# A change to a kernel

A Trainium2 kernel in raw Bass. Each change is traced through the code before it is run; then its result is given, and at the end why.

## The inputs

From the reference program:

~~~python
kernel_name = 'mk_xattn_seq_d2_seqx_r8_2ecdf2'
~~~

The reference program's inputs, by name, type and shape:

~~~text
x: float32 [64, 128, 128]
ctx_1024: float32 [64, 77, 128]
mask_Bx1xSxS2_ff0: float32 [64, 1, 128, 77]
mask_1x1xSxS2_ff0: float32 [1, 1, 128, 77]
mask_1xSxS2_bk1: bool [1, 128, 77]
L0_xattn_ln1_w: float32 [128]
L0_xattn_ln2_w: float32 [128]
L0_xattn_Wq: float32 [128, 1024]
L0_xattn_Wk: float32 [128, 256]
L0_xattn_Wv: float32 [128, 256]
L0_xattn_Wo: float32 [1024, 128]
L0_xattn_Wgate: float32 [128, 512]
L0_xattn_Wup: float32 [128, 512]
L0_xattn_Wdown: float32 [512, 128]
L1_xattn_position_encoding: float32 [1, 512, 128]
L1_xattn_content_bias: float32 [16, 64]
L1_xattn_position_bias: float32 [16, 64]
L1_xattn_segment_encoding: float32 [2, 16, 64]
L1_xattn_segment_bias: float32 [16, 64]
L1_xattn_Wq: float32 [128, 16, 64]
L1_xattn_Wk: float32 [128, 16, 64]
L1_xattn_Wv: float32 [128, 16, 64]
L1_xattn_Wr: float32 [128, 16, 64]
L1_xattn_Wo: float32 [128, 16, 64]
L1_xattn_ln1_gamma: float32 [128]
L1_xattn_ln1_beta: float32 [128]
L1_xattn_W1: float32 [128, 512]
L1_xattn_b1: float32 [512]
L1_xattn_W2: float32 [512, 128]
L1_xattn_b2: float32 [128]
L1_xattn_ln2_gamma: float32 [128]
L1_xattn_ln2_beta: float32 [128]
~~~

## The kernel

This version passes the check below. Parts that the changes do not touch are left out, as marked.

~~~python
from contextlib import ExitStack
import concourse.bass as bass
from concourse import mybir
F32 = mybir.dt.float32
U8 = mybir.dt.uint8
ALU = mybir.AluOpType
ACT = mybir.ActivationFunctionType
AX = mybir.AxisListType
B, S, C, H = 64, 128, 77, 128
NH, D = 16, 64
CC = NH // 2
GKV = 4
FF = 512
FC = FF // 128
J = S + C - 1
CW1 = C + 1
VW = D + 1
# ... lines 18 to 23 left out
def at_least(eng, sem, value):
    if isinstance(value, int) and value <= 0:
        return
    eng.wait_ge(sem, value)
def upto_last(count):
    return min(count, B) if isinstance(count, int) else count
# ... lines 30 to 35 left out
def by_pairs(eng, first, end, step):
    with eng.Fori(first // 2, end // 2) as half:
        for k in range(2):
            step(2 * half + (first % 2 + k), (first + k) % 2)
# ... lines 40 to 43 left out
def layer0(nc, d, x1T, ident, ps, halfneg):
    with ExitStack() as ctx:
# ... lines 46 to 53 left out
        wd = sb("wd", [128, FC, H])
# ... lines 55 to 57 left out
        XC = [sb(f"XC{p}", [128, 2, H]) for p in range(2)]
        XT = [sb(f"XT{p}", [128, S]) for p in range(2)]
        CT = [sb(f"CT{p}", [128, C]) for p in range(2)]
# ... lines 61 to 65 left out
        rstd = [sb(f"rstd{p}", [128, 2]) for p in range(2)]
# ... lines 67 to 70 left out
        VA = [sb(f"VA{p}", [C, GKV, VW]) for p in range(2)]
        QA = sb("QA", [128, NH, D])
        QB = sb("QB", [128, NH, D])
        QT = sb("QT", [128, CC, S])
# ... lines 75 to 81 left out
        XP = sb("XP", [128, H])
# ... lines 83 to 90 left out
        HT = sb("HT", [128, FC, S])
# ... lines 92 to 99 left out
        q_parts, q_roped, k_parts, k_roped = sem("q_parts"), sem("q_roped"), sem("k_parts"), sem("k_roped")
        qt_ready, kt_ready, qt_out, kt_out = sem("qt_ready"), sem("kt_ready"), sem("qt_out"), sem("kt_out")
        s_ready, s_masked, s_max, s_centred, p_ready = (sem(n) for n in ("s_ready", "s_masked", "s_max", "s_centred", "p_ready"))
        pt_ready, pt_out, pt_out_v = sem("pt_ready"), sem("pt_out"), sem("pt_out_v")
        pv_ready, sum_inv, a_ready = sem("pv_ready"), sem("sum_inv"), sem("a_ready")
        at_ready, at_out, wo_ready, xp_ready = sem("at_ready"), sem("at_out"), sem("wo_ready"), sem("xp_ready")
        sq2_ready, mean2_ready, rstd2_ready, hn_ready = (sem(n) for n in ("sq2_ready", "mean2_ready", "rstd2_ready", "hn_ready"))
        hnt_ready, hnt_out, gate_ready, up_ready = (sem(n) for n in ("hnt_ready", "hnt_out", "gate_ready", "up_ready"))
        tanh_ready, silu_ready, ht_ready = sem("tanh_ready"), sem("silu_ready"), sem("ht_ready")
        down_ready, x1t_out = sem("down_ready"), sem("x1t_out")
# ... lines 110 to 112 left out
        def _(sp):
            def load(b, p):
# ... lines 115 to 120 left out
                sp.dma_start(XT[p][:, :], d["xT"][b, :, :]).then_inc(x_in[p], 16)
                sp.dma_start(CT[p][:, :], d["ctxT"][:, b, :]).then_inc(x_in[p], 16)
# ... lines 123 to 133 left out
            sp.dma_start(wd[:, :, :], d["wd"]).then_inc(w_in, 16)
# ... lines 135 to 140 left out
            by_pairs(sp, 2, B, both)
        @block.tensor
        def _(pe):
            def project(f, p):
                at_least(pe, x_in[p], 40 * (f - p) + 80)
                at_least(pe, s_masked, 2 * f)
                for k in range(2):
                    mm = nc.tensor.matmul(ps[:, k, :], XT[p][:, :], wq[:, k * 512:(k + 1) * 512], start=True, stop=True)
                mm.then_inc(q_ready, 1)
            def project_kv(f, p):
                at_least(pe, xp_ready, f - 1)
# ... lines 152 to 158 stand in the diff
                for g, bank in enumerate((3, 4, 5, 7)):
                    for n in range(4 * g, 4 * g + 4):
                        mm = nc.tensor.transpose(ps[0:C, bank, (n % 4) * S:(n % 4 + 1) * S], P[:, n, :], ident[:, :])
                    mm.then_inc(pt_ready, 1)
            def transpose_normed(e):
                pe.wait_ge(hn_ready, e + 1)
                nc.tensor.transpose(ps[:, 6, 0:S], HN[:, :], ident[:, :]).then_inc(hnt_ready, 1)
            def gate_up(e):
                pe.wait_ge(hnt_out, e + 1)
                for k in range(FC):
                    mm = nc.tensor.matmul(ps[:, 6, k * S:(k + 1) * S], wgu[:, k * 128:(k + 1) * 128], HNT[:, :],
                                          start=True, stop=True)
                mm.then_inc(gate_ready, 1)
                at_least(pe, pt_out_v, upto_last(e + 2))
                for k in range(FC):
                    mm = nc.tensor.matmul(ps[:, 7, k * S:(k + 1) * S], wgu[:, FF + k * 128:FF + (k + 1) * 128], HNT[:, :],
                                          start=True, stop=True)
                mm.then_inc(up_ready, 1)
            def weigh_values(m, p):
                pe.wait_ge(pt_out, 3 * (m + 1))
                pe.wait_ge(pt_out_v, m + 1)
                for k, (a, z) in enumerate(BANKS):
                    for n in range(a, z):
                        g = n // 4
# ... lines 183 to 210 stand in the diff
                                                  KT[64 * u:64 * u + 64, k, :], start=True, stop=True)
                    mm.then_inc(s_ready, 1)
            def transpose_attn(m):
                pe.wait_ge(a_ready, 3 * (m + 1))
                for k in range(2):
                    for c in range(4 * k, 4 * k + 4):
                        mm = nc.tensor.transpose(ps[:, 3 + k, (c % 4) * S:(c % 4 + 1) * S],
                                                 A[:, c * 128:(c + 1) * 128], ident[:, :])
# ... lines 219 to 227 stand in the diff
                    mm = nc.tensor.matmul(ps[:, 2, 0:H], AT[:, c, :], wo[:, c, :], start=(c == 0), stop=(c == CC - 1))
                mm.then_inc(wo_ready, 1)
            def step(t, p, front=True, mid=True, end=True):
# ... lines 231 to 252 stand in the diff
            pe.wait_ge(w_scaled, 3)
            step(-1, 1, mid=False, end=False)
            step(0, 0, end=False)
            step(1, 1)
            step(2, 0)
            by_pairs(pe, 3, B - 1, step)
# ... lines 259 to 261 left out
        def _(act):
            def kv_evict(f, p):
# ... lines 264 to 267 left out
                nc.scalar.activation(KS[:, :], ps[0:C, 2, 0:GKV * D], ACT.Copy, scale=rstd[p][0:C, 1:2])
                nc.scalar.activation(VA[p][:, :, 0:D], ps[0:C, 2, GKV * D:].rearrange("c (g d) -> c g d", g=GKV),
                                     ACT.Copy, scale=rstd[p][0:C, 1:2]).then_inc(kv_out, 1)
            def probs_evict(m):
                for g, bank in enumerate((3, 4, 5)):
# ... lines 273 to 275 left out
                    nc.scalar.copy(PT[:, 4 * g:4 * g + 4, :], ps[0:C, bank, :].rearrange("c (n q) -> c n q", n=4)).then_inc(pt_out, 1)
            def normed_evict(e):
                act.wait_ge(hnt_ready, e + 1)
                at_least(act, up_ready, e)
                nc.scalar.copy(HNT[:, :], ps[:, 6, 0:S]).then_inc(hnt_out, 1)
            def tanh(e):
# ... lines 282 to 294 stand in the diff
                    nc.scalar.activation(P[:, 8 * k:8 * k + 8, :], P[:, 8 * k:8 * k + 8, :], ACT.Exp).then_inc(p_ready, 1)
            def attn_evict(m):
                at_least(act, wo_ready, m)
                for k in range(2):
                    act.wait_ge(at_ready, 2 * m + k + 1)
# ... lines 300 to 320 stand in the diff
            step(-1, 1, mid=False, end=False)
            step(0, 0, end=False)
            step(1, 1)
            step(2, 0)
            by_pairs(act, 3, B - 1, step)
# ... lines 326 to 328 left out
        def _(dve):
            def mean_squares(f, p):
                at_least(dve, x_in[p], 40 * (f - p) + 80)
                at_least(dve, summed, f)
                nc.vector.tensor_tensor(sq[:, :, :], XC[p][:, :, :], XC[p][:, :, :], ALU.mult).then_inc(squared, 1)
                dve.wait_ge(squared, f + 1)
                nc.vector.tensor_reduce(ss[:, :], sq[:, :, :], AX.X, ALU.add).then_inc(summed, 1)
                dve.wait_ge(summed, f + 1)
                at_least(dve, rstd_ready, f)
                nc.vector.tensor_scalar(ms[:, :], ss[:, :], 1.0 / H, EPS0, ALU.mult, ALU.add).then_inc(mean_ready, 1)
            def scaled_rope(f, p):
                dve.wait_ge(rstd_ready, f + 1)
                at_least(dve, q_parts, f)
                nc.vector.tensor_scalar(rope_s[:, :], rope_q[:, :], rstd[p][:, 0:1], None, ALU.mult).then_inc(rope_s_ready, 1)
            def rope(f):
# ... lines 344 to 350 left out
                nc.vector.tensor_tensor(QB[:, :, D // 2:], q[:, :, 0:D // 2], bcast_mid(rope_s[:, D + D // 2:], NH),
                                        ALU.mult).then_inc(q_parts, 1)
            def probs_evict(m):
                dve.wait_ge(pt_ready, 4 * (m + 1))
                at_least(dve, pv_ready, m)
                nc.vector.tensor_copy(PT[:, 12:16, :], ps[0:C, 7, :].rearrange("c (n q) -> c n q", n=4)).then_inc(pt_out_v, 1)
            def silu(e):
                dve.wait_ge(tanh_ready, e + 1)
                at_least(dve, ht_ready, e)
                nc.vector.scalar_tensor_tensor(SG[:, :], TH[:, :], 1.0, ps[:, 6, :], ALU.add, ALU.mult).then_inc(silu_ready, 1)
                dve.wait_ge(silu_ready, e + 1)
                dve.wait_ge(up_ready, e + 1)
                at_least(dve, down_ready, e)
                nc.vector.tensor_tensor(HT[:, :, :].rearrange("p k q -> p (k q)"), SG[:, :], ps[:, 7, :], ALU.mult).then_inc(ht_ready, 1)
            def normalise(m):
                dve.wait_ge(pv_ready, m + 1)
                at_least(dve, a_ready, 3 * m)
                for k, (a, z) in enumerate(BANKS):
                    o = ps[:, 3 + k, 0:(z - a) * VW].rearrange("p (n d) -> p n d", d=VW)
                    nc.vector.reciprocal(RS[:, a:z].unsqueeze(2), o[:, :, D:VW]).then_inc(sum_inv, 1)
                at_least(dve, at_ready, 2 * m)
                for k, (a, z) in enumerate(BANKS):
                    o = ps[:, 3 + k, 0:(z - a) * VW].rearrange("p (n d) -> p n d", d=VW)
                    dve.wait_ge(sum_inv, 3 * m + k + 1)
                    nc.vector.tensor_tensor(A[:, a * D:z * D].rearrange("p (n d) -> p n d", d=D), o[:, :, 0:D],
                                            bcast_last(RS[:, a:z], D), ALU.mult).then_inc(a_ready, 1)
            def mask_max(f, p):
                at_least(dve, pt_ready, 4 * f)
                at_least(dve, s_centred, 2 * f)
                for k in range(2):
                    dve.wait_ge(s_ready, 2 * f + k + 1)
# ... lines 382 to 384 left out
                    nc.vector.tensor_tensor(P[:, 8 * k:8 * k + 8, :].rearrange("p (k n) c -> p k n c", k=2), sc, mk,
                                            ALU.add).then_inc(s_masked, 1)
                for k in range(2):
                    dve.wait_ge(s_masked, 2 * f + k + 1)
                    nc.vector.tensor_reduce(MX[:, 8 * k:8 * k + 8], P[:, 8 * k:8 * k + 8, :], AX.X, ALU.max).then_inc(s_max, 1)
            def residual_norm(m, p):
# ... lines 391 to 393 left out
                nc.vector.tensor_tensor(XP[:, :], ps[:, 2, 0:H], XR[p][:, :], ALU.add).then_inc(xp_ready, 1)
# ... lines 395 to 403 left out
            def step(t, p, front=True, mid=True, end=True, more=True):
                if front:
                    rope(t + 1)
                if mid:
                    probs_evict(t)
                if end:
                    silu(t - 1)
                if mid:
                    normalise(t)
                if front:
                    mask_max(t + 1, 1 - p)
                    if more:
                        mean_squares(t + 2, p)
                if mid:
                    residual_norm(t, p)
                if front and more:
                    scaled_rope(t + 2, p)
            for p in range(2):
                last = nc.vector.memset(XC[p][:, :, :], 0.0)
            last.then_inc(pads, 1)
            for p in range(2):
                last = nc.vector.memset(VA[p][:, :, :], 1.0)
# ... lines 426 to 475 left out
            def step(t, p, front=True, mid=True, more=True):
                if front:
                    rope_keys(t + 1)
                    rope_sum(t + 1)
                    centre(t + 1)
                    if more:
                        rstd_x(t + 2, p)
                if mid:
                    rstd_mlp(t)
# ... lines 485 to 494 left out
def prepare1(nc, d, t, ident, ones, ps):
    MT, GM, WT, U, DW, DC, ctxT = t["MT"], t["GM"], t["WT"], t["U"], t["DW"], t["DC"], t["ctxT"]
# ... lines 497 to 633 left out
def position_terms(nc, t, bd, x1T, ps):
    GM, WT, U = t["GM"], t["WT"], t["U"]
    with ExitStack() as ctx:
# ... lines 637 to 643 left out
        stored = [sem(f"stored{p}") for p in range(2)]
# ... lines 645 to 651 left out
            def step(k, p):
                at_least(act, g_ready, 3 * (k - 1))
                nc.scalar.copy(xq[p][:, :, :], x1T[:, :, bass.ds(2 * k, 2)].rearrange("p b s -> p s b")).then_inc(xq_ready, 1)
            loop(act, step)
        @block.tensor
        def _(pe):
            def step(k, p):
                pe.wait_ge(xq_ready, k + 1)
                at_least(pe, w_added, 3 * (k - 1))
                for g, (a, z) in enumerate(BANKS):
                    nc.tensor.matmul(ps[:, 3 * p + g, 0:(z - a) * CW1], xq[p][:, :, :].rearrange("p s b -> p (s b)"),
                                     GM[:, a:z, bass.ds(S - 2 - 2 * k, CW1)], start=True, stop=True).then_inc(g_ready, 1)
            loop(pe, step)
        @block.vector
        def _(dve):
            def step(k, p):
                at_least(dve, stored[p], 16 * (k - p))
                for g, (a, z) in enumerate(BANKS):
                    dve.wait_ge(g_ready, 3 * k + g + 1)
                    nc.vector.tensor_tensor(ev[p][:, a:z, :], ps[:, 3 * p + g, 0:(z - a) * CW1].rearrange("p (n c) -> p n c", c=CW1),
                                            WT[:, a:z, bass.ds(S - 2 - 2 * k, CW1)], ALU.add).then_inc(w_added, 1)
            loop(dve, step)
        @block.gpsimd
        def _(pool):
            def step(k, p):
                pool.wait_ge(w_added, 3 * k + 3)
                nc.gpsimd.tensor_tensor(ev[p][:, :, :], ev[p][:, :, :], U[:, :, :], ALU.add).then_inc(u_added, 1)
            loop(pool, step)
        @block.sync
        def _(sp):
            def step(k, p):
                dma_after(sp, u_added, k + 1)
                for s in range(2):
                    sp.dma_start(bd[:, 2 * k + s, :], ev[p][64 * s:64 * s + 64, :, :].rearrange("b n c -> b (n c)")).then_inc(stored[p], 16)
            loop(sp, step)
            for p in range(2):
                sp.wait_ge(stored[p], 32 * (S // 4))
def layer1(nc, d, t, bd, out, x1T, ident, ps, halfneg):
    MT, DW, DC, ctxT = t["MT"], t["DW"], t["DC"], t["ctxT"]
    with ExitStack() as ctx:
# ... lines 692 to 695 left out
        wv = sb("wv", [128, NH * D])
# ... lines 697 to 700 left out
        rows = sb("rows", [128, 5, H])
# ... lines 702 to 704 left out
        XT = [sb(f"XT{p}", [128, S]) for p in range(2)]
        CT = [sb(f"CT{p}", [128, C]) for p in range(2)]
        BD = [sb(f"BD{p}", [128, NH, CW1]) for p in range(2)]
        DS = sb("DS", [128, NH])
        T = sb("T", [128, NH, C])
        Z = sb("Z", [128, NH, 2, C])
        X1 = [sb(f"X1{p}", [128, H]) for p in range(2)]
        VA = [sb(f"VA{p}", [C, NH, VW]) for p in range(2)]
# ... lines 713 to 718 left out
        Y = sb("Y", [128, 2, H])
        st = sb("st", [128, 2, 6])
        mv = sb("mv", [128, 2, 2])
        ve = sb("ve", [128, 2])
        rs = sb("rs", [128, 2])
        NRM = sb("NRM", [128, 2, H])
        Z1 = sb("Z1", [128, H])
        ZB = sb("ZB", [128, H])
        ZT = sb("ZT", [128, S])
        HT = sb("HT", [128, FC, S])
        OUT = [sb(f"OUT{p}", [128, H]) for p in range(2)]
        w_in, pads = sem("w_in"), sem("pads")
        bd_in = [sem(f"bd_in{p}") for p in range(2)]
# ... lines 732 to 739 stand in the diff
        @block.sync
        def _(sp):
            def load(b, p):
# ... lines 743 to 749 left out
            for tile, n in ((wv, "wv1"), (w1, "w1"), (b1, "b1"), (seg8, "seg"), (nm, "cmask")):
# ... lines 751 to 753 left out
            sp.dma_start(rows[:, :, :], d["rows"].partition_broadcast(128)).then_inc(w_in, 16)
            def step(b, p):
                load(b, p)
                store(b - 2, p)
            def store(b, p):
                dma_after(sp, e["out_ready"], b + 1)
                sp.dma_start(out[b, :, :], OUT[p][:, :]).then_inc(stored[p], 16)
            by_pairs(sp, 2, B, step)
            store(B - 2, 0)
            store(B - 1, 1)
            for p in range(2):
                sp.wait_ge(stored[p], 16 * (B // 2))
        @block.tensor
# ... lines 767 to 772 stand in the diff
            def fold_context(f, part):
                if part == 0:
                    at_least(pe, e["s_added"], 3 * f)
                for k in range(3):
                    if part == 1:
                        pe.wait_ge(e["z_out"], 3 * f + k + 1)
# ... lines 779 to 783 left out
                    mm.then_inc(e["z_ready"], 1)
            def transpose_probs(m):
# ... lines 786 to 792 stand in the diff
                        mm = nc.tensor.transpose(ps[0:C, bank, (n % 4) * S:(n % 4 + 1) * S], P[:, n, :], ident[:, :])
                    mm.then_inc(e["pt_ready"], 1)
            def transpose_normed(b):
                pe.wait_ge(e["z1_ready"], b + 1)
                nc.tensor.transpose(ps[:, 6, 0:S], Z1[:, :], ident[:, :]).then_inc(e["zt_ready"], 1)
            def up(b):
                pe.wait_ge(e["zt_out"], b + 1)
                for k in range(FC):
                    mm = nc.tensor.matmul(ps[:, 6, k * S:(k + 1) * S], w1[:, k * 128:(k + 1) * 128], ZT[:, :], start=True, stop=True)
                mm.then_inc(e["h_ready"], 1)
            def weigh_values(m, p):
                pe.wait_ge(e["pt_out"], 3 * (m + 1))
                pe.wait_ge(e["pt_out_v"], m + 1)
                for k, (a, z) in enumerate(BANKS):
                    for n in range(a, z):
                        mm = nc.tensor.matmul(ps[:, 3 + k, (n - a) * VW:(n - a + 1) * VW], PT[:, n, :], VA[p][:, n, :],
# ... lines 809 to 821 stand in the diff
                    pe.wait_ge(e["z_out"], 3 * f + 6)
                else:
                    pe.wait_ge(e["s_added"], 3 * f)
                for k, (a, z) in enumerate(BANKS):
                    nc.tensor.matmul(ps[:, k, 0:(z - a) * C], XT[p][:, :], Z[:, a:z, p, :],
                                     start=True, stop=True).then_inc(e["s_ready"], 1)
            def transpose_attn(m):
                pe.wait_ge(e["a_ready"], 3 * (m + 1))
                for k in range(2):
                    for c in range(4 * k, 4 * k + 4):
                        mm = nc.tensor.transpose(ps[:, 3 + k, (c % 4) * S:(c % 4 + 1) * S], A[:, c * 128:(c + 1) * 128], ident[:, :])
                    mm.then_inc(e["at_ready"], 1)
            def down(b):
                pe.wait_ge(e["ht_out"], b + 1)
                for k in range(FC):
                    mm = nc.tensor.matmul(ps[:, 5, 0:H], HT[:, k, :], w2[:, k, :], start=(k == 0), stop=(k == FC - 1))
# ... lines 838 to 850 stand in the diff
                    transpose_probs(t)
                if front and p == 1:
                    fold_context(t + 1, 1)
                if end:
                    transpose_normed(t - 1)
                    up(t - 1)
# ... lines 857 to 864 stand in the diff
                    down(t - 1)
# ... lines 866 to 876 stand in the diff
        def _(act):
            def fetch(f, p):
                at_least(act, e["s_ready"], 3 * (f - 1))
                nc.scalar.copy(XT[p][:, :], x1T[:, f, :])
                nc.scalar.copy(CT[p][:, :], ctxT[:, f, :]).then_inc(e["xt_ready"], 1)
            def fold_evict(f, part):
                if part == 0:
                    at_least(act, e["s_ready"], 3 * f)
                for k in range(3 * part, 3 * part + 3):
                    a, z = Z_HEADS[k]
                    act.wait_ge(e["z_ready"], 3 * f + k + 1)
                    nc.scalar.copy(Z[:, a:z, :, :].rearrange("p n b c -> p (n b c)"), ps[:, k % 3, 0:(z - a) * 2 * C]) \
                        .then_inc(e["z_out"], 1)
            def probs_evict(m):
                for g, bank in enumerate((3, 4, 5)):
# ... lines 892 to 894 left out
                    nc.scalar.copy(PT[:, 4 * g:4 * g + 4, :], ps[0:C, bank, :].rearrange("c (n q) -> c n q", n=4)).then_inc(e["pt_out"], 1)
            def normed_evict(b):
                act.wait_ge(e["zt_ready"], b + 1)
                at_least(act, e["h_ready"], b)
                nc.scalar.copy(ZT[:, :], ps[:, 6, 0:S]).then_inc(e["zt_out"], 1)
            def relu(b):
                act.wait_ge(e["h_ready"], b + 1)
                at_least(act, e["down_ready"], b)
                for k in range(FC):
                    last = nc.scalar.activation(HT[:, k, :], ps[:, 6, k * S:(k + 1) * S], ACT.Relu, bias=b1[:, k:k + 1])
                last.then_inc(e["ht_out"], 1)
            def values_evict(f, p):
# ... lines 907 to 913 stand in the diff
                    nc.scalar.activation(P[:, a:z, :], P[:, a:z, :], ACT.Exp).then_inc(e["p_ready"], 1)
            def attn_evict(m):
                at_least(act, e["wo_ready"], m)
                for k in range(2):
# ... lines 918 to 925 stand in the diff
                    fold_evict(t + 1, 1)
# ... lines 927 to 939 stand in the diff
            fetch(0, 0)
            step(-1, 1, mid=False, end=False)
            step(0, 0, end=False)
            step(1, 1)
            step(2, 0)
            by_pairs(act, 3, B - 3, step)
            step(B - 3, 1)
            step(B - 2, 0, more=False)
            step(B - 1, 1, front=False)
            step(B, 0, front=False, mid=False)
        @block.vector
        def _(dve):
            def segment_diff(f, p):
                dve.wait_ge(e["dd_ready"], f + 1)
                at_least(dve, e["t_seg"], f)
                nc.vector.tensor_tensor(DS[:, :], ps[:, 7, 0:NH], DC[:, :], ALU.add)
                at_least(dve, e["y_ready"], f - 1)
                nc.vector.tensor_copy(X1[p][:, :], ps[:, 7, 128:256]).then_inc(e["ds_ready"], 1)
            def probs_evict(m):
                dve.wait_ge(e["pt_ready"], 4 * (m + 1))
                at_least(dve, e["pv_ready"], m)
                nc.vector.tensor_copy(PT[:, 12:16, :], ps[0:C, 7, :].rearrange("c (n q) -> c n q", n=4)).then_inc(e["pt_out_v"], 1)
            def normalise(m):
                dve.wait_ge(e["pv_ready"], m + 1)
                at_least(dve, e["a_ready"], 3 * m)
                for k, (a, z) in enumerate(BANKS):
                    o = ps[:, 3 + k, 0:(z - a) * VW].rearrange("p (n d) -> p n d", d=VW)
                    nc.vector.reciprocal(RS[:, a:z].unsqueeze(2), o[:, :, D:VW]).then_inc(e["sum_inv"], 1)
                at_least(dve, e["at_ready"], 2 * m)
                for k, (a, z) in enumerate(BANKS):
                    o = ps[:, 3 + k, 0:(z - a) * VW].rearrange("p (n d) -> p n d", d=VW)
                    dve.wait_ge(e["sum_inv"], 3 * m + k + 1)
                    nc.vector.tensor_tensor(A[:, a * D:z * D].rearrange("p (n d) -> p n d", d=D), o[:, :, 0:D],
                                            bcast_last(RS[:, a:z], D), ALU.mult).then_inc(e["a_ready"], 1)
            def add_max(f):
# ... lines 975 to 977 left out
                for k, (a, z) in enumerate(BANKS):
                    dve.wait_ge(e["s_ready"], 3 * f + k + 1)
                    nc.vector.tensor_tensor(P[:, a:z, :], ps[:, k, 0:(z - a) * C].rearrange("p (n c) -> p n c", c=C),
                                            T[:, a:z, :], ALU.add).then_inc(e["s_added"], 1)
                for k, (a, z) in enumerate(BANKS):
                    dve.wait_ge(e["s_added"], 3 * f + k + 1)
                    nc.vector.tensor_reduce(MX[:, a:z], P[:, a:z, :], AX.X, ALU.max).then_inc(e["s_max"], 1)
# ... lines 985 to 991 stand in the diff
                nc.vector.bn_stats(st[:, k, :], Y[:, k, :]).then_inc(stat, 1)
                dve.wait_ge(stat, 2 * b + 1)
                dve.nop(nofuse=True)
# ... lines 995 to 1037 stand in the diff
        def _(pool):
            def terms(f, p):
                pool.wait_ge(e["ds_ready"], f + 1)
                at_least(pool, e["s_added"], 3 * f)
                nc.gpsimd.tensor_tensor(T[:, :, :], bcast_mid(seg[:, :], NH), bcast_last(DS[:, :], C), ALU.mult).then_inc(e["t_seg"], 1)
                pool.wait_ge(e["t_seg"], f + 1)
                nc.gpsimd.tensor_tensor(T[:, :, :], T[:, :, :], bcast_mid(nm[:, :], NH), ALU.add).then_inc(e["t_mask"], 1)
# ... lines 1045 to 1085 stand in the diff
            return ctx.enter_context(nc.sbuf_tensor(name, shape, dt))
        ps = ctx.enter_context(nc.psum_tensor("ps", [128, 8, BANK], F32))
        bd = nc.dram_tensor("bd_scratch", [B, S, NH * CW1], F32, kind="Internal").ap()
        ident = sb("ident", [128, 128])
        ones = sb("ones", [128, 128])
        halfneg = sb("halfneg", [128, 2])
        x1T = sb("x1T", [128, B, S])
        c_in = ctx.enter_context(nc.semaphore("c_in"))
        with nc.Block() as block:
            @block.sync
            def _(sp):
                sp.dma_start(ident[:, :], d["ident"]).then_inc(c_in, 16)
# ... lines 1098 to 1104 left out
        with nc.sbuf_tensor("GM", [128, NH, J], F32) as GM, nc.sbuf_tensor("WT", [128, NH, J], F32) as WT, \
                nc.sbuf_tensor("U", [128, NH, CW1], F32) as U:
# ... lines 1107 to 1162 left out
~~~

## The check

Each version is built for the chip and then run in the instruction-level simulator with its race detector on. The run must end, and the outputs must be finite and agree with the reference within bounds. A version can fail by a data race, a semaphore race, a deadlock, NaN or inf, wrong values, a read of memory that it has not written, or a refusal by the build. The simulator fills memory that was never written with NaN and refuses most reads of bytes that still belong to an earlier tile. The race detector takes semaphore waits and drains, with what follows from them, as order. Queue order serves between TensorE's matmuls and transposes, except in the row-tile case below; on another engine it does not order a compute instruction's write after an earlier compute instruction's read, whatever the distance. It also counts as data races, when nothing orders them, two engines on one PSUM bank and 32-partition quadrant, reads included; two matmuls from different row tiles of one tiling mode into one bank and quadrant; and two Pool instructions in which different Q7 cores both read or both write the same 16 partitions, the cores being counted from each operand's start partition. A wait on an engine's compute instruction covers its earlier compute instructions. Most reads of SBUF or PSUM bytes last written under another tensor's name are refused, padding included.

## Change 1, to the kernel above

~~~diff
--- before.py
+++ after.py
@@ -152,7 +152,6 @@
                 nc.tensor.matmul(ps[0:C, 2, :], CT[p][:, :], wkv[:, :], start=True, stop=True).then_inc(kv_ready, 1)
             def transpose_probs(m):
                 at_least(pe, at_out, 2 * m)
-                at_least(pe, x1t_out, m - 1)
                 at_least(pe, a_ready, 3 * m)
                 at_least(pe, s_masked, 2 * (m + 1))
                 pe.wait_ge(p_ready, 2 * (m + 1))
@@ -183,28 +182,31 @@
                         mm = nc.tensor.matmul(ps[:, 3 + k, (n - a) * VW:(n - a + 1) * VW], PT[:, n, :], VA[p][:, g, :],
                                               start=True, stop=True)
                 mm.then_inc(pv_ready, 1)
-            def transpose_qk(f):
-                at_least(pe, silu_ready, f - 1)
-                at_least(pe, ht_ready, f - 1)
-                if isinstance(f, int) and f < 2:
-                    at_least(pe, pt_out_v, f)
-                    at_least(pe, xp_ready, f - 1)
-                pe.wait_ge(q_roped, f + 1)
-                for k in range(2):
-                    for c in range(4 * k, 4 * k + 4):
-                        mm = nc.tensor.transpose(ps[:, 6 + k, (c % 4) * S:(c % 4 + 1) * S],
-                                                 QA[:, 2 * c:2 * c + 2, :].rearrange("q u d -> q (u d)"), ident[:, :])
-                    mm.then_inc(qt_ready, 1)
+            def transpose_k(f):
                 pe.wait_ge(kv_out, f + 1)
                 pe.wait_ge(k_roped, f + 1)
                 for a in range(2):
                     mm = nc.tensor.transpose(ps[:, 2, a * C:(a + 1) * C], KA[:, a * 128:(a + 1) * 128], ident[0:C, 0:C])
                 mm.then_inc(kt_ready, 1)
+            def transpose_q(f, k):
+                if k == 0:
+                    at_least(pe, silu_ready, f - 1)
+                    if isinstance(f, int) and f < 2:
+                        at_least(pe, s_masked, 2 * f)
+                        at_least(pe, pt_out_v, f)
+                    pe.wait_ge(q_roped, f + 1)
+                else:
+                    at_least(pe, ht_ready, f - 1)
+                for c in range(4 * k, 4 * k + 4):
+                    mm = nc.tensor.transpose(ps[:, 6 + k, (c % 4) * S:(c % 4 + 1) * S],
+                                             QA[:, 2 * c:2 * c + 2, :].rearrange("q u d -> q (u d)"), ident[:, :])
+                mm.then_inc(qt_ready, 1)
             def scores(f):
-                pe.wait_ge(qt_out, 2 * (f + 1))
                 pe.wait_ge(kt_out, f + 1)
                 pe.wait_ge(q_parts, f + 1)
+                at_least(pe, x1t_out, f - 1)
                 for k in range(2):
+                    pe.wait_ge(qt_out, 2 * f + k + 1)
                     for i in range(4):
                         for u in range(2):
                             mm = nc.tensor.matmul(ps[:, S_BANKS[2 * k + u], i * C:(i + 1) * C], QT[64 * u:64 * u + 64, 4 * k + i, :],
@@ -219,9 +221,11 @@
                     mm.then_inc(at_ready, 1)
             def down(e):
                 pe.wait_ge(ht_ready, e + 1)
+                at_least(pe, q_parts, upto_last(e + 3))
+                at_least(pe, s_masked, 2 * upto_last(e + 2))
                 for k in range(FC):
-                    nc.tensor.matmul(ps[:, 5, 0:S], wd[:, k, :], HT[:, k, :], start=(k == 0), stop=False)
-                nc.tensor.matmul(ps[:, 5, 0:S], XP[:, :], ident[:, :], start=False, stop=True).then_inc(down_ready, 1)
+                    nc.tensor.matmul(ps[:, 0, 0:S], wd[:, k, :], HT[:, k, :], start=(k == 0), stop=False)
+                nc.tensor.matmul(ps[:, 0, 0:S], XP[:, :], ident[:, :], start=False, stop=True).then_inc(down_ready, 1)
             def project_out(m):
                 pe.wait_ge(at_out, 2 * (m + 1))
                 for c in range(CC):
@@ -231,22 +235,24 @@
                 if front:
                     project(t + 1, 1 - p)
                     project_kv(t + 1, 1 - p)
+                if end:
+                    transpose_normed(t - 1)
                 if mid:
                     transpose_probs(t)
                 if end:
-                    transpose_normed(t - 1)
                     gate_up(t - 1)
                 if mid:
                     weigh_values(t, p)
                 if front:
-                    transpose_qk(t + 1)
+                    transpose_k(t + 1)
+                    transpose_q(t + 1, 0)
+                if end:
+                    down(t - 1)
+                if front:
+                    transpose_q(t + 1, 1)
                     scores(t + 1)
                 if mid:
                     transpose_attn(t)
-                if end:
-                    if mid:
-                        pe.wait_ge(a_ready, 3 * (t + 1))
-                    down(t - 1)
                 if mid:
                     project_out(t)
             pe.wait_ge(w_in, 16 * NW)
@@ -282,13 +288,13 @@
                 act.wait_ge(gate_ready, e + 1)
                 at_least(act, silu_ready, e)
                 nc.scalar.activation(TH[:, :], ps[:, 6, :], ACT.Tanh, scale=0.5).then_inc(tanh_ready, 1)
-            def qk_evict(f):
+            def k_evict(f):
                 at_least(act, s_ready, 2 * f)
-                for k in range(2):
-                    act.wait_ge(qt_ready, 2 * f + k + 1)
-                    nc.scalar.copy(QT[:, 4 * k:4 * k + 4, :], ps[:, 6 + k, :].rearrange("c (n q) -> c n q", n=4)).then_inc(qt_out, 1)
                 act.wait_ge(kt_ready, f + 1)
                 nc.scalar.copy(KT[:, :, :], ps[:, 2, 0:2 * C].rearrange("p (a c) -> p a c", a=2)).then_inc(kt_out, 1)
+            def q_evict(f, k):
+                act.wait_ge(qt_ready, 2 * f + k + 1)
+                nc.scalar.copy(QT[:, 4 * k:4 * k + 4, :], ps[:, 6 + k, :].rearrange("c (n q) -> c n q", n=4)).then_inc(qt_out, 1)
             def exps(f):
                 for k in range(2):
                     act.wait_ge(s_centred, 2 * f + k + 1)
@@ -300,21 +306,25 @@
                     nc.scalar.copy(AT[:, 4 * k:4 * k + 4, :], ps[:, 3 + k, :].rearrange("c (n q) -> c n q", n=4)).then_inc(at_out, 1)
             def x1_evict(e):
                 act.wait_ge(down_ready, e + 1)
-                nc.scalar.copy(x1T[:, e, :], ps[:, 5, 0:S]).then_inc(x1t_out, 1)
+                nc.scalar.copy(x1T[:, e, :], ps[:, 0, 0:S]).then_inc(x1t_out, 1)
             def step(t, p, front=True, mid=True, end=True):
                 if front:
                     kv_evict(t + 1, 1 - p)
+                if end:
+                    normed_evict(t - 1)
                 if mid:
                     probs_evict(t)
                 if end:
-                    normed_evict(t - 1)
                     tanh(t - 1)
                 if front:
-                    qk_evict(t + 1)
-                if mid:
-                    attn_evict(t)
+                    k_evict(t + 1)
+                    q_evict(t + 1, 0)
                 if end:
                     x1_evict(t - 1)
+                if front:
+                    q_evict(t + 1, 1)
+                if mid:
+                    attn_evict(t)
                 if front:
                     exps(t + 1)
             act.wait_ge(pads, 2)
@@ -732,8 +742,8 @@
         stored = [sem(f"stored{p}") for p in range(2)]
         names = ("seg_ready xt_ready dd_ready ds_ready t_seg t_mask t_ready z_ready z_out v_ready v_out s_ready s_added s_max "
                  "s_centred p_ready pt_ready pt_out pt_out_v pv_ready sum_inv a_ready at_ready at_out wo_ready "
-                 "y_ready stat1 var1 rstd1 nrm1 gam1 z1_ready zb_ready zt_ready zt_out h_ready ht_out down_ready "
-                 "w_ready stat2 var2 rstd2 nrm2 gam2 out_ready").split()
+                 "y_ready stat1 var1 rstd1 nrm1 z1_ready zb_ready zt_ready zt_out h_ready ht_out down_ready "
+                 "w_ready stat2 var2 rstd2 nrm2 out_ready").split()
         e = {n: sem(n) for n in names}
         NW = 8
         block = ctx.enter_context(nc.Block())
@@ -767,6 +777,7 @@
         def _(pe):
             def front1(f, p):
                 pe.wait_ge(e["xt_ready"], f + 1)
+                at_least(pe, e["pt_out_v"], f - 1)
                 at_least(pe, e["v_out"], 2 * f)
                 nc.tensor.matmul(ps[:, 7, 0:NH], XT[p][:, :], DW[:, :], start=True, stop=True)
                 nc.tensor.transpose(ps[:, 7, 128:256], XT[p][:, :], ident[:, :]).then_inc(e["dd_ready"], 1)
@@ -786,7 +797,7 @@
                 at_least(pe, e["at_out"], 2 * m)
                 at_least(pe, e["a_ready"], 3 * m)
                 at_least(pe, e["w_ready"], m - 1)
-                pe.wait_ge(e["ds_ready"], upto_last(m + 2))
+                pe.wait_ge(e["v_out"], 2 * upto_last(m + 2))
                 pe.wait_ge(e["p_ready"], 3 * (m + 1))
                 for g, bank in enumerate((3, 4, 5, 7)):
                     for n in range(4 * g, 4 * g + 4):
@@ -809,13 +820,11 @@
                                               start=True, stop=True)
                 mm.then_inc(e["pv_ready"], 1)
             def values(f, p):
-                at_least(pe, e["ht_out"], f - 1)
-                at_least(pe, e["pt_out_v"], f)
-                if isinstance(f, int):
-                    pe.wait_ge(e["ds_ready"], f + 1)
-                    at_least(pe, e["y_ready"], f - 1)
-                for k in range(2):
-                    nc.tensor.matmul(ps[0:C, 6 + k, :], CT[p][:, :], wv[:, k * 512:(k + 1) * 512], start=True, stop=True) \
+                at_least(pe, e["w_ready"], f - 2)
+                at_least(pe, e["a_ready"], 3 * (f - 1))
+                pe.wait_ge(e["ds_ready"], f + 1)
+                for k, bank in enumerate((5, 7)):
+                    nc.tensor.matmul(ps[0:C, bank, :], CT[p][:, :], wv[:, k * 512:(k + 1) * 512], start=True, stop=True) \
                         .then_inc(e["v_ready"], 1)
             def scores(f, p):
                 if p == 0:
@@ -838,13 +847,12 @@
                 mm.then_inc(e["down_ready"], 1)
             def project_out(m, p):
                 pe.wait_ge(e["at_out"], 2 * (m + 1))
-                pe.wait_ge(e["v_out"], 2 * upto_last(m + 2))
                 for c in range(CC):
                     mm = nc.tensor.matmul(ps[:, 6, 0:H], AT[:, c, :], wo[:, c, :], start=(c == 0), stop=(c == CC - 1))
                 mm.then_inc(e["wo_ready"], 1)
-            def step(t, p, front=True, mid=True, end=True):
-                if front:
-                    front1(t + 1, 1 - p)
+            def step(t, p, front=True, mid=True, end=True, more=True):
+                if front:
+                    values(t + 1, 1 - p)
                     if p == 1:
                         fold_context(t + 1, 0)
                 if mid:
@@ -857,8 +865,9 @@
                 if mid:
                     weigh_values(t, p)
                 if front:
-                    values(t + 1, 1 - p)
                     scores(t + 1, 1 - p)
+                    if more:
+                        front1(t + 2, p)
                 if mid:
                     transpose_attn(t)
                 if end:
@@ -866,11 +875,14 @@
                 if mid:
                     project_out(t, p)
             pe.wait_ge(w_in, 16 * NW)
+            front1(0, 0)
             step(-1, 1, mid=False, end=False)
             step(0, 0, end=False)
             step(1, 1)
             step(2, 0)
-            by_pairs(pe, 3, B - 1, step)
+            by_pairs(pe, 3, B - 3, step)
+            step(B - 3, 1)
+            step(B - 2, 0, more=False)
             step(B - 1, 1, front=False)
             step(B, 0, front=False, mid=False)
         @block.scalar
@@ -907,7 +919,7 @@
                 at_least(act, e["pv_ready"], f - 1)
                 for k in range(2):
                     act.wait_ge(e["v_ready"], 2 * f + k + 1)
-                    nc.scalar.copy(VA[p][:, 8 * k:8 * k + 8, 0:D], ps[0:C, 6 + k, :].rearrange("c (n d) -> c n d", d=D)).then_inc(e["v_out"], 1)
+                    nc.scalar.copy(VA[p][:, 8 * k:8 * k + 8, 0:D], ps[0:C, 5 + 2 * k, :].rearrange("c (n d) -> c n d", d=D)).then_inc(e["v_out"], 1)
             def exps(f):
                 for k, (a, z) in enumerate(BANKS):
                     act.wait_ge(e["s_centred"], 3 * f + k + 1)
@@ -918,8 +930,12 @@
                     act.wait_ge(e["at_ready"], 2 * m + k + 1)
                     nc.scalar.copy(AT[:, 4 * k:4 * k + 4, :], ps[:, 3 + k, :].rearrange("c (n q) -> c n q", n=4)).then_inc(e["at_out"], 1)
             def step(t, p, front=True, mid=True, end=True, more=True):
-                if front and p == 1:
-                    fold_evict(t + 1, 0)
+                if front and more:
+                    fetch(t + 2, p)
+                if front:
+                    values_evict(t + 1, 1 - p)
+                    if p == 1:
+                        fold_evict(t + 1, 0)
                 if mid:
                     probs_evict(t)
                 if front and p == 1:
@@ -927,13 +943,9 @@
                 if end:
                     normed_evict(t - 1)
                     relu(t - 1)
-                if front:
-                    values_evict(t + 1, 1 - p)
                 if mid:
                     attn_evict(t)
                 if front:
-                    if more:
-                        fetch(t + 2, p)
                     exps(t + 1)
             act.wait_ge(pads, 1)
             act.wait_ge(w_in, 16 * NW)
@@ -985,7 +997,7 @@
                     dve.wait_ge(e["s_max"], 3 * f + k + 1)
                     nc.vector.tensor_tensor(P[:, a:z, :], P[:, a:z, :], bcast_last(MX[:, a:z], C), ALU.subtract) \
                         .then_inc(e["s_centred"], 1)
-            def layer_norm(k, b, source_ready):
+            def layer_norm(k, b, source_ready, outp, done, scale_row, shift_row):
                 stat, var, rstd, nrm = (e[n + str(k + 1)] for n in ("stat", "var", "rstd", "nrm"))
                 dve.wait_ge(source_ready, b + 1)
                 at_least(dve, stat, 2 * b)
@@ -995,43 +1007,50 @@
                 nc.vector.bn_aggr(mv[:, k, :], st[:, k, :]).then_inc(stat, 1)
                 dve.wait_ge(stat, 2 * b + 2)
                 nc.vector.tensor_scalar(ve[:, k:k + 1], mv[:, k, 1:2], EPS1, None, ALU.add).then_inc(var, 1)
+                nc.vector.scalar_tensor_tensor(NRM[:, k, :], Y[:, k, :], mv[:, k, 0:1], rows[:, scale_row, :],
+                                               ALU.subtract, ALU.mult).then_inc(nrm, 1)
+                dve.wait_ge(nrm, b + 1)
                 dve.wait_ge(rstd, b + 1)
-                at_least(dve, e["gam" + str(k + 1)], b)
-                nc.vector.tensor_scalar(NRM[:, k, :], Y[:, k, :], mv[:, k, 0:1], rs[:, k:k + 1], ALU.subtract, ALU.mult).then_inc(nrm, 1)
+                nc.vector.scalar_tensor_tensor(outp, NRM[:, k, :], rs[:, k:k + 1], rows[:, shift_row, :],
+                                               ALU.mult, ALU.add).then_inc(done, 1)
             def norm1(m, p):
                 dve.wait_ge(e["wo_ready"], m + 1)
-                at_least(dve, e["nrm1"], m)
                 nc.vector.tensor_tensor(Y[:, 0, :], ps[:, 6, 0:H], X1[p][:, :], ALU.add).then_inc(e["y_ready"], 1)
-                layer_norm(0, m, e["y_ready"])
-            def norm2(b):
+                at_least(dve, e["zt_ready"], m)
+                at_least(dve, e["zb_ready"], m)
+                layer_norm(0, m, e["y_ready"], Z1[:, :], e["z1_ready"], 0, 1)
+            def norm2(b, p):
                 dve.wait_ge(e["down_ready"], b + 1)
                 dve.wait_ge(e["zb_ready"], b + 1)
-                at_least(dve, e["nrm2"], b)
                 nc.vector.tensor_tensor(Y[:, 1, :], ps[:, 5, 0:H], ZB[:, :], ALU.add).then_inc(e["w_ready"], 1)
-                layer_norm(1, b, e["w_ready"])
-            def step(t, p, front=True, mid=True, end=True):
-                if front:
-                    segment_diff(t + 1, 1 - p)
+                at_least(dve, stored[p], 8 * (b - p))
+                layer_norm(1, b, e["w_ready"], OUT[p][:, :], e["out_ready"], 3, 4)
+            def step(t, p, front=True, mid=True, end=True, more=True):
                 if mid:
                     probs_evict(t)
                     normalise(t)
                 if front:
                     add_max(t + 1)
+                    if more:
+                        segment_diff(t + 2, p)
+                if mid:
+                    norm1(t, p)
                 if end:
-                    norm2(t - 1)
-                if mid:
-                    norm1(t, p)
+                    norm2(t - 1, 1 - p)
             for p in range(2):
                 last = nc.vector.memset(VA[p][:, :, :], 1.0)
             last.then_inc(pads, 1)
             dve.wait_ge(w_in, 16 * NW)
             nc.vector.tensor_copy(seg[:, :], seg8[:, :])
             nc.vector.tensor_scalar(nm[:, :], nm[:, :], -1e30, None, ALU.mult).then_inc(e["seg_ready"], 1)
+            segment_diff(0, 0)
             step(-1, 1, mid=False, end=False)
             step(0, 0, end=False)
             step(1, 1)
             step(2, 0)
-            by_pairs(dve, 3, B - 1, step)
+            by_pairs(dve, 3, B - 3, step)
+            step(B - 3, 1)
+            step(B - 2, 0, more=False)
             step(B - 1, 1, front=False)
             step(B, 0, front=False, mid=False)
         @block.gpsimd
@@ -1045,41 +1064,32 @@
                 pool.wait_ge(e["t_mask"], f + 1)
                 at_least(pool, bd_in[p], 16 * (f - p) + 32)
                 nc.gpsimd.tensor_tensor(T[:, :, :], T[:, :, :], BD[p][:, :, 0:C], ALU.add).then_inc(e["t_ready"], 1)
-            def weigh_norm(k, b, scale_row, shift_row, outp, done):
-                var, rstd, nrm, gam = (e[n + str(k + 1)] for n in ("var", "rstd", "nrm", "gam"))
-                pool.wait_ge(var, b + 1)
-                at_least(pool, nrm, b)
-                nc.gpsimd.tensor_tensor(rs[:, k:k + 1], ve[:, k:k + 1], halfneg[:, 0:1], ALU.pow).then_inc(rstd, 1)
-                pool.wait_ge(nrm, b + 1)
-                nc.gpsimd.tensor_tensor(NRM[:, k, :], NRM[:, k, :], rows[:, scale_row, :], ALU.mult).then_inc(gam, 1)
-                pool.wait_ge(gam, b + 1)
-                nc.gpsimd.tensor_tensor(outp, NRM[:, k, :], rows[:, shift_row, :], ALU.add).then_inc(done, 1)
+            def rstd(k, b):
+                pool.wait_ge(e[f"var{k + 1}"], b + 1)
+                nc.gpsimd.tensor_tensor(rs[:, k:k + 1], ve[:, k:k + 1], halfneg[:, 0:1], ALU.pow).then_inc(e[f"rstd{k + 1}"], 1)
             def norm1(m):
-                at_least(pool, e["zt_ready"], m)
-                at_least(pool, e["zb_ready"], m)
-                weigh_norm(0, m, 0, 1, Z1[:, :], e["z1_ready"])
+                rstd(0, m)
                 pool.wait_ge(e["z1_ready"], m + 1)
-                at_least(pool, e["w_ready"], m)
                 nc.gpsimd.tensor_tensor(ZB[:, :], Z1[:, :], rows[:, 2, :], ALU.add).then_inc(e["zb_ready"], 1)
-            def norm2(b, p):
-                at_least(pool, stored[p], 8 * (b - p))
-                weigh_norm(1, b, 3, 4, OUT[p][:, :], e["out_ready"])
-            def step(t, p, front=True, mid=True, end=True):
-                if front:
-                    terms(t + 1, 1 - p)
+            def step(t, p, mid=True, end=True, more=True):
+                if mid:
+                    norm1(t)
                 if end:
-                    norm2(t - 1, 1 - p)
-                if mid:
-                    norm1(t)
+                    rstd(1, t - 1)
+                if more:
+                    terms(t + 2, p)
             pool.wait_ge(w_in, 16 * NW)
             pool.wait_ge(e["seg_ready"], 1)
+            terms(0, 0)
             step(-1, 1, mid=False, end=False)
             step(0, 0, end=False)
             step(1, 1)
             step(2, 0)
-            by_pairs(pool, 3, B - 1, step)
-            step(B - 1, 1, front=False)
-            step(B, 0, front=False, mid=False)
+            by_pairs(pool, 3, B - 3, step)
+            step(B - 3, 1)
+            step(B - 2, 0, more=False)
+            step(B - 1, 1, more=False)
+            step(B, 0, mid=False, more=False)
 def build(nc, d, out):
     with ExitStack() as ctx:
         def sb(name, shape, dt=F32):
~~~

### Trace

1. The diff, hunk by hunk.
 - Layer0 `transpose_probs`: drops the `x1t_out` wait (bank 5).
 - `transpose_qk` splits into `transpose_k` (bank 2) and `transpose_q(f, k)` (banks 6, 7). `scores` waits per half on `qt_out` and on `x1t_out`.
 - `down` moves from bank 5 to bank 0, with waits on `q_parts` and `s_masked`.
 - The layer0 PE step is reordered. ACT gets `k_evict`/`q_evict`, `x1_evict` from bank 0, and a new order.
 - Layer1 names: `gam1`, `gam2` go.
 - `front1` (bank 7) gains a `pt_out_v` wait and runs one step earlier, as `front1(t + 2, p)`.
 - `transpose_probs` waits `v_out`. `values` uses banks 5 and 7 with new waits, and `project_out` loses its `v_out` wait.
 - ACT: `fetch` and `values_evict` go to the head of the step.
 - DVE: `layer_norm` now applies scale and shift through `rows`, writing `Z1`/`OUT`. Its step becomes `add_max`, `segment_diff(t + 2, p)`, `norm1`, `norm2`.
 - Pool: `rstd`, `norm1` without its `w_ready` wait, `terms(t + 2, p)`; PE, DVE and Pool with new prologues and tails.

2. Layer0 bank 0. Can `down(t-1)` overwrite the q projection before it is read? It waits `q_parts` ≥ e+3 = t+2, which `rope(t+1)` raises on its last printed instruction. At t=63, e=62 gives 65, clamped to 64; the loop's last trip t=62 gives e+3=64. `s_masked` ≥ 2(t+1) covers scores(t). Then `scores(t+1)` waits `x1t_out` ≥ t, raised by `x1_evict(t-1)`. Order on PE is down, transpose_q 1, scores, and on ACT x1_evict, q_evict 1: they match. Closed.

3. Layer0 tail: does down(63) wait for `x1_evict(62)` to read bank 0? `ht_ready` ≥ 64 comes from silu(63), which waits `tanh_ready` 64; tanh(63) follows x1_evict(62) on ACT, and a wait covers that engine's earlier instructions. Closed.

4. Layer0 banks 6 and 7. `transpose_q(f,0)` waits `silu_ready` ≥ f-1, and half 1 waits `ht_ready` ≥ f-1, so both gate reads are over. For f=1, `pt_out_v` ≥ 1 and `s_masked` ≥ 2 stand explicitly; for f ≥ 2, `gate_up` has waited `pt_out_v` ≥ t+1. `transpose_normed(62)` at t=63 has no `project` before it, so is mask_max(63)'s read over? `hn_ready` 63 is the normalised row that follows residual_norm(62), which comes after mask_max(63) on DVE. The line that raises it is left out, as is `S_BANKS`; the half-wise score wait suits any map that keeps the first half out of bank 7. Nothing printed contradicts it.

5. Layer1 PE banks. `values(t+1)` writes banks 5 and 7 after `w_ready` ≥ t-1, `a_ready` ≥ 3t and `ds_ready` ≥ t+2. These cover norm2(t-2), normalise(t-1) and segment_diff(t+1). `transpose_probs(t)` then waits `v_out` ≥ 2(t+2), clamped to 128 at t=63. `front1(t+2)` waits `v_out` ≥ 2(t+2) and `pt_out_v` ≥ t+1. ACT reads bank `5 + 2 * k`, that is 5 and 7. Closed.

6. `fetch(t+2, p)` overwrites XT[p] and CT[p] at the head of ACT step t. It waits `s_ready` ≥ 3(t+1), met by scores(t) in PE step t-1, and that covers front1(t) and values(t). No cycle: step(-1) fetches 1 with bound 0, and step(0) fetches 2 with bound 3. Closed.

7. DVE order in layer1, first trips. `segment_diff(f, p)` is untouched and holds `at_least(dve, e["y_ready"], f - 1)` before it copies into `X1[p]`. The bound protects X1[p] until norm1(f-2) has read it. `y_ready` is raised only in `norm1(m, p)`, once per m, so it reaches m+1 there.
 - Prologue `segment_diff(0, 0)`: bound -1, skipped.
 - step(-1): `add_max(0)`, then `segment_diff(1, 1)`: bound 0, skipped.
 - step(0, 0, end=False): `probs_evict(0)`, `normalise(0)`, `add_max(1)`, then `segment_diff(2, 0)`: bound 2-1 = 1.
 The new step puts `segment_diff(t + 2, p)` before `if mid: norm1(t, p)`. Has any norm1 run by then? step(-1) has mid=False, so `y_ready` is 0.

8. Could another engine meet that bound? `y_ready` is incremented only by the DVE tensor_tensor into `Y[:, 0, :]`. The wait sits in DVE's own stream, and norm1(0) follows it in the same stream. The Trainium skill ("VectorE: DVE Perf Modes", and the PSUM page's strict FIFO note) gives no way for a later DVE instruction to pass a blocked one. PE can finish `project_out(0)`, so `wo_ready` reaches 1, but DVE never gets to that wait. In general step t asks for t+1 while only t is reached. Before the change, segment_diff(t+1) asked for t, met by norm1(t-1) one step earlier. The suspicion stands: DVE stops for ever in step 0.

9. What follows from the stop: `ds_ready` stays at 2, so Pool's `terms(2, 0)` and PE's `values(2, 0)`, which wants 3, stall too. ACT runs short of `v_ready`. Pool `norm1(0)` waits for `var1` 1, which never comes. The run cannot end.

10. `layer_norm` hazards. The second `scalar_tensor_tensor` waits `nrm` and `rstd`. The next NRM write follows a `stat` wait on this call's own bn_aggr, which covers the earlier read of NRM. `rs` is rewritten only after `var` b+1. Two fp32 SBUF tensors plus a [P,1] scalar are legal on DVE. Closed.

11. ZB. Pool `norm1(m)` lost `at_least(pool, e["w_ready"], m)`, and DVE now runs norm1(t) before norm2(t-1). After `z1_ready` t+1 Pool writes ZB for t, while norm2(t-1) on DVE still has to read ZB for t-1. Nothing orders the two. This would be a race from step 1, where norm2(0) first runs.

12. Bank 5 at the tail. down(63) in step 64 waits only `ht_out` 64. norm2(62) reads bank 5 after norm1(63) on DVE, and no `transpose_probs(64)` waits `w_ready`. A second unordered pair, reached only at the end.

13. Ranking. The self-wait of step 7 is certain on every schedule and falls in layer1 step 0. The ZB race needs norm2(0) in step 1, and the bank 5 race needs step 64; neither is ever reached. Layer0 showed no printed fault. The forecast is a hang in layer1, with DVE waiting on `y_ready` ≥ 1, which only its own later instruction can raise.

Verdict before the run: it deadlocks (chance of passing: 2 in 100).

### Result

The version deadlocked.

~~~text
DeadlockException: Deadlock detected!
simulate(): machine quiescent with 47 timeline(s) still parked — deadlock:
  core 0 I-2804: parked on SemWait { wait: SyncWait { sync_type: semaphore, id: 217, ant_name: Some("l1_out_ready"), wait_mode: sem_ge_reg, wait_value: None, wait_reg: Some("SP_tmp_2787") }, receive_overhead_ns: 0 }
  core 0 I-2947: parked on SemWait { wait: SyncWait { sync_type: semaphore, id: 178, ant_name: Some("l1_ds_ready"), wait_mode: sem_ge_imm, wait_value: Some(3), wait_reg: None }, receive_overhead_ns: 29 }
  core 0 I-3682: parked on SemWait { wait: SyncWait { sync_type: semaphore, id: 184, ant_name: Some("l1_v_ready"), wait_mode: sem_ge_imm, wait_value: Some(5), wait_reg: None }, receive_overhead_ns: 8 }
[cut]
~~~

## Trying a fix

Steps 7 to 9 found it: `l1_ds_ready` at 3 and `l1_v_ready` at 5 are the waits for `segment_diff(2, 0)` and `values(2, 0)`. The cut message hides the `y_ready` line. The repair tried puts `norm1(t, p)` first, and mends the pairs of steps 11 and 12.

~~~diff
--- before.py
+++ after.py
@@ -843,4 +843,5 @@
             def down(b):
                 pe.wait_ge(e["ht_out"], b + 1)
+                at_least(pe, e["w_ready"], b)
                 for k in range(FC):
                     mm = nc.tensor.matmul(ps[:, 5, 0:H], HT[:, k, :], w2[:, k, :], start=(k == 0), stop=(k == FC - 1))
@@ -1032,8 +1033,8 @@
                 if front:
                     add_max(t + 1)
-                    if more:
-                        segment_diff(t + 2, p)
                 if mid:
                     norm1(t, p)
+                if front and more:
+                    segment_diff(t + 2, p)
                 if end:
                     norm2(t - 1, 1 - p)
@@ -1071,4 +1072,5 @@
                 rstd(0, m)
                 pool.wait_ge(e["z1_ready"], m + 1)
+                at_least(pool, e["w_ready"], m)
                 nc.gpsimd.tensor_tensor(ZB[:, :], Z1[:, :], rows[:, 2, :], ALU.add).then_inc(e["zb_ready"], 1)
             def step(t, p, mid=True, end=True, more=True):
~~~

`norm1(t, p)` raises `y_ready` to t+1 before `segment_diff(t + 2, p)` asks for it, and needs nothing from that call. The `w_ready` waits order ZB and the last bank 5 write after `norm2`; its add precedes its `rstd` wait, so Pool is not caught in a cycle. The risk is a left-out wait in `load` or `add_max`, or a layer1 race that the stop hid. The printed chains close, so a pass is likely. Chance of passing: 85 in 100.

The patched version passed the check.

The run confirms that `norm1(t, p)` ahead of `segment_diff(t + 2, p)` ends the deadlock; the patched version was not run on a chip. It cures the fault and keeps the two-item lead, but gives up having DS ready before `norm1(t, p)`; `X1[p]` could not be refilled there, since `norm1(t, p)` has still to read it. The move of the whole call is not the only repair: the `y_ready` wait guards only the copy into `X1[p]`, so that copy with its wait and increment could have gone after `norm1(t, p)` alone. Pool gets back a `w_ready` wait that the change had dropped, and `down` gets one that binds at the tail. No run tested either wait alone.

## Why change 1 failed

A wait whose only raiser stands later in the same engine's stream is never met. The rule comes from the code together with the Trainium skill's statement that VectorE's queue is strict FIFO. A chip would hang as well.

In the passing kernel `segment_diff(t + 1, 1 - p)` reused the X1 buffer that `norm1(t-1)` had finished reading one step earlier, so its place before `norm1(t, p)` did no harm.

The trace in hindsight. Steps 7 and 8 decided it, and both hold. Step 9 foresaw the parked waits. Step 4 leaned on left-out lines (`S_BANKS`, the raiser of `hn_ready`), so it was weaker ground than the rest.

The results do not settle steps 11 and 12. The hang came before either race could be reached, and the patched version orders both pairs, so no run met them unordered. The printed lines support both: without the `w_ready` waits nothing orders Pool's write of ZB after `norm2(t-1)`, nor `down(63)` after the bank 5 read of `norm2(62)`.

To carry over. When a producer call is moved one item ahead in an engine's step, recompute every wait inside it in each prologue step, in the loop and in the tail, and check that the increment it still needs does not come from a later instruction of that same engine. Here the fault already showed in `step(0, 0, end=False)`, before the first full step.
